# Gated layer's slot pass: selection matrices rebuilt on chip instead of stored to DRAM and reloaded

A Trainium2 kernel in raw Bass, reviewed for correctness before it was run.

## The reference

~~~python
import numpy as np
import jax
import jax.numpy as jnp
def _softmax(x, axis=-1):
    return jax.nn.softmax(x, axis=axis)
def _gelu(x):
    return jax.nn.gelu(x, approximate=True)
def _silu(x):
    return jax.nn.silu(x)
def _sigmoid(x):
    return jax.nn.sigmoid(x)
def _layernorm(x, axis=-1, eps=1e-05):
    m = jnp.mean(x, axis=axis, keepdims=True)
    v = jnp.var(x, axis=axis, keepdims=True)
    return (x - m) / jnp.sqrt(v + eps)
def _scatter_add(tgt, idx, src, axis=0):
    return tgt.at[idx].add(src)
def _segment_sum(src, seg, n):
    return jax.ops.segment_sum(src, seg, n)
kernel_name = 'mk_gnn_resnorm_d4_gnn_r16_336a2b'
def setup_inputs(seed: int=0):
    np.random.seed(seed)
    _w = jnp.asarray
    def _rec_inputs():
        import jax
        import jax.numpy as jnp
        _gk = jax.random.key(seed)
        x = -0.000202 + 1 * jax.random.normal(jax.random.fold_in(_gk, 1), (6250, 64), jnp.float32)
        _s = jax.random.randint(jax.random.fold_in(_gk, 2), (100000,), 0, 6250, jnp.int32)
        _d = jax.random.randint(jax.random.fold_in(_gk, 3), (100000,), 0, 6250, jnp.int32)
        _loop = jnp.arange(6250, dtype=jnp.int32)
        src = jnp.concatenate([_s, _d, _loop])
        dst = jnp.concatenate([_d, _s, _loop])
        _o = jnp.argsort(dst, stable=True)
        src = src[_o]
        dst = dst[_o]
        edge_attr_64 = -9.77346e-05 + 0.999888 * jax.random.normal(jax.random.fold_in(_gk, 12), (206250, 64), jnp.float32)
        return (x, src, dst, edge_attr_64)
    x, src, dst, edge_attr_64 = _rec_inputs()
    def _L0_gnn_setup():
        import jax, jax.numpy as jnp
        import numpy as np
        NUM_NODES = 6250
        NUM_HYPEREDGES = 12500
        NNZ = 75000
        IN_DIM = 64
        HID_DIM = 64
        OUT_DIM = 64
        def _hypergraph_conv(x, node_idx, edge_idx, D_inv, B_inv, W, b):
            xt = x @ W
            e = B_inv[:, None] * jax.ops.segment_sum(xt[node_idx], edge_idx, num_segments=NUM_HYPEREDGES)
            out = D_inv[:, None] * jax.ops.segment_sum(e[edge_idx], node_idx, num_segments=NUM_NODES)
            return out + b
        key = jax.random.key(seed)
        k1, k2, k3, k4, k5, k6, k7, k8 = jax.random.split(key, 8)
        x = jax.random.normal(k1, (NUM_NODES, IN_DIM), dtype=jnp.float32)
        node_idx = jax.random.randint(k2, (NNZ,), 0, NUM_NODES, dtype=jnp.int64)
        edge_idx = jax.random.randint(k3, (NNZ,), 0, NUM_HYPEREDGES, dtype=jnp.int64)
        hyperedge_index = jnp.stack([node_idx, edge_idx], axis=0)
        s1 = 1.0 / np.sqrt(IN_DIM)
        s2 = 1.0 / np.sqrt(HID_DIM)
        W1 = jax.random.uniform(k4, (IN_DIM, HID_DIM), jnp.float32, -s1, s1)
        b1 = jax.random.uniform(k5, (HID_DIM,), jnp.float32, -s1, s1)
        W2 = jax.random.uniform(k6, (HID_DIM, OUT_DIM), jnp.float32, -s2, s2)
        b2 = jax.random.uniform(k7, (OUT_DIM,), jnp.float32, -s2, s2)
        return {'x': x, 'hyperedge_index': hyperedge_index, 'W1': W1, 'b1': b1, 'W2': W2, 'b2': b2}
    _L0_gnn_all = _L0_gnn_setup()
    _L0_gnn_in = {k: v for k, v in _L0_gnn_all.items() if k in ('W1', 'b1', 'W2', 'b2')}
    del _L0_gnn_all
    def _L1_gnn_setup():
        import jax, jax.numpy as jnp
        import numpy as np
        N_NODES = 3125
        N_EDGES = 50000
        D = 64
        H = 128
        key = jax.random.key(seed)
        ks = jax.random.split(key, 8)
        s = 0.05
        return {'nodes': jax.random.normal(ks[0], (N_NODES, D), jnp.float32), 'edges': jax.random.normal(ks[1], (N_EDGES, D), jnp.float32), 'We1': jax.random.normal(ks[2], (3 * D, H), jnp.float32) * s, 'be1': jnp.zeros((H,), jnp.float32), 'We2': jax.random.normal(ks[3], (H, D), jnp.float32) * s, 'be2': jnp.zeros((D,), jnp.float32), 'Wn1': jax.random.normal(ks[4], (2 * D, H), jnp.float32) * s, 'bn1': jnp.zeros((H,), jnp.float32), 'Wn2': jax.random.normal(ks[5], (H, D), jnp.float32) * s, 'bn2': jnp.zeros((D,), jnp.float32), 'senders': jax.random.randint(ks[6], (N_EDGES,), 0, N_NODES, jnp.int32), 'receivers': jax.random.randint(ks[7], (N_EDGES,), 0, N_NODES, jnp.int32)}
    _L1_gnn_all = _L1_gnn_setup()
    _L1_gnn_in = {k: v for k, v in _L1_gnn_all.items() if k in ('We1', 'be1', 'We2', 'be2', 'Wn1', 'bn1', 'Wn2', 'bn2')}
    del _L1_gnn_all
    def _L2_gnn_setup():
        import jax, jax.numpy as jnp
        import numpy as np
        N_NODES = 6250
        key = jax.random.key(seed)
        ks = jax.random.split(key, 11)
        d_in, d_out = (64, 64)
        n_edges = 100000
        x = jax.random.normal(ks[0], (N_NODES, d_in), dtype=jnp.float32)
        edge_index = jax.random.randint(ks[1], (2, n_edges), 0, N_NODES, dtype=jnp.int64)
        s = 1.0 / np.sqrt(d_in)
        return {'x': x, 'edge_index': edge_index, 'W_key': jax.random.normal(ks[2], (d_in, d_out), dtype=jnp.float32) * s, 'b_key': jax.random.normal(ks[3], (d_out,), dtype=jnp.float32) * s, 'W_query': jax.random.normal(ks[4], (d_in, d_out), dtype=jnp.float32) * s, 'b_query': jax.random.normal(ks[5], (d_out,), dtype=jnp.float32) * s, 'W_value': jax.random.normal(ks[6], (d_in, d_out), dtype=jnp.float32) * s, 'b_value': jax.random.normal(ks[7], (d_out,), dtype=jnp.float32) * s, 'W_skip': jax.random.normal(ks[8], (d_in, d_out), dtype=jnp.float32) * s, 'b_skip': jax.random.normal(ks[9], (d_out,), dtype=jnp.float32) * s}
    _L2_gnn_all = _L2_gnn_setup()
    _L2_gnn_in = {k: v for k, v in _L2_gnn_all.items() if k in ('W_key', 'b_key', 'W_query', 'b_query', 'W_value', 'b_value', 'W_skip', 'b_skip')}
    del _L2_gnn_all
    def _L3_gnn_setup():
        import jax, jax.numpy as jnp
        import numpy as np
        N_NODES = 12500
        EMBED_DIM = 64
        N_EDGES = 312500
        def _lightgcn_forward(x, edge_index):
            n = x.shape[0]
            loop = jnp.arange(n, dtype=edge_index.dtype)
            row = jnp.concatenate([edge_index[0], loop])
            col = jnp.concatenate([edge_index[1], loop])
            w = jnp.ones(row.shape[0], dtype=x.dtype)
            deg = jax.ops.segment_sum(w, row, num_segments=n)
            inv_deg = 1.0 / (deg + 1e-08)
            w = w * inv_deg[row]
            deg2 = jax.ops.segment_sum(w, row, num_segments=n)
            inv_sqrt = jnp.where(deg2 > 0, jax.lax.rsqrt(deg2 + 1e-08), 0.0)
            w = inv_sqrt[row] * w * inv_sqrt[col]
            h = jax.ops.segment_sum(w[:, None] * x[col], row, num_segments=n)
            return h
        key = jax.random.key(seed)
        k1, k2 = jax.random.split(key)
        x = jax.random.normal(k1, (N_NODES, EMBED_DIM), dtype=jnp.float32)
        edge_index = jax.random.randint(k2, (2, N_EDGES), 0, N_NODES, dtype=jnp.int64)
        return {'x': x, 'edge_index': edge_index}
    _L3_gnn_all = _L3_gnn_setup()
    _L3_gnn_in = {k: v for k, v in _L3_gnn_all.items() if k in ()}
    del _L3_gnn_all
    return {'x': x, 'src': src, 'dst': dst, 'edge_attr_64': edge_attr_64, 'L0_gnn_W1': _L0_gnn_in['W1'], 'L0_gnn_b1': _L0_gnn_in['b1'], 'L0_gnn_W2': _L0_gnn_in['W2'], 'L0_gnn_b2': _L0_gnn_in['b2'], 'L1_gnn_We1': _L1_gnn_in['We1'], 'L1_gnn_be1': _L1_gnn_in['be1'], 'L1_gnn_We2': _L1_gnn_in['We2'], 'L1_gnn_be2': _L1_gnn_in['be2'], 'L1_gnn_Wn1': _L1_gnn_in['Wn1'], 'L1_gnn_bn1': _L1_gnn_in['bn1'], 'L1_gnn_Wn2': _L1_gnn_in['Wn2'], 'L1_gnn_bn2': _L1_gnn_in['bn2'], 'L2_gnn_W_key': _L2_gnn_in['W_key'], 'L2_gnn_b_key': _L2_gnn_in['b_key'], 'L2_gnn_W_query': _L2_gnn_in['W_query'], 'L2_gnn_b_query': _L2_gnn_in['b_query'], 'L2_gnn_W_value': _L2_gnn_in['W_value'], 'L2_gnn_b_value': _L2_gnn_in['b_value'], 'L2_gnn_W_skip': _L2_gnn_in['W_skip'], 'L2_gnn_b_skip': _L2_gnn_in['b_skip']}
def reference(x, src, dst, edge_attr_64, L0_gnn_W1, L0_gnn_b1, L0_gnn_W2, L0_gnn_b2, L1_gnn_We1, L1_gnn_be1, L1_gnn_We2, L1_gnn_be2, L1_gnn_Wn1, L1_gnn_bn1, L1_gnn_Wn2, L1_gnn_bn2, L2_gnn_W_key, L2_gnn_b_key, L2_gnn_W_query, L2_gnn_b_query, L2_gnn_W_value, L2_gnn_b_value, L2_gnn_W_skip, L2_gnn_b_skip):
    import jax
    import jax.numpy as jnp
    def _L0_gnn_ref(x, hyperedge_index, W1, b1, W2, b2):
        import jax, jax.numpy as jnp
        import numpy as np
        NUM_NODES = 6250
        NUM_HYPEREDGES = 12500
        NNZ = 75000
        IN_DIM = 64
        HID_DIM = 64
        OUT_DIM = 64
        def _hypergraph_conv(x, node_idx, edge_idx, D_inv, B_inv, W, b):
            xt = x @ W
            e = B_inv[:, None] * jax.ops.segment_sum(xt[node_idx], edge_idx, num_segments=NUM_HYPEREDGES)
            out = D_inv[:, None] * jax.ops.segment_sum(e[edge_idx], node_idx, num_segments=NUM_NODES)
            return out + b
        node_idx = hyperedge_index[0]
        edge_idx = hyperedge_index[1]
        ones = jnp.ones((node_idx.shape[0],), dtype=x.dtype)
        D = jax.ops.segment_sum(ones, node_idx, num_segments=NUM_NODES)
        B = jax.ops.segment_sum(ones, edge_idx, num_segments=NUM_HYPEREDGES)
        D_inv = jnp.where(D > 0, 1.0 / D, 0.0)
        B_inv = jnp.where(B > 0, 1.0 / B, 0.0)
        h = jax.nn.relu(_hypergraph_conv(x, node_idx, edge_idx, D_inv, B_inv, W1, b1))
        y = _hypergraph_conv(h, node_idx, edge_idx, D_inv, B_inv, W2, b2)
        return y
    def _L1_gnn_ref(nodes, edges, We1, be1, We2, be2, Wn1, bn1, Wn2, bn2, senders, receivers):
        import jax, jax.numpy as jnp
        import numpy as np
        N_NODES = 3125
        N_EDGES = 50000
        D = 64
        H = 128
        edge_in = jnp.concatenate([edges, nodes[receivers], nodes[senders]], axis=-1)
        h = jax.nn.relu(edge_in @ We1 + be1)
        new_edges = h @ We2 + be2
        agg = jax.ops.segment_sum(new_edges, receivers, num_segments=nodes.shape[0])
        node_in = jnp.concatenate([agg, nodes], axis=-1)
        h2 = jax.nn.relu(node_in @ Wn1 + bn1)
        new_nodes = h2 @ Wn2 + bn2
        return new_nodes
    def _L2_gnn_ref(x, edge_index, W_key, b_key, W_query, b_query, W_value, b_value, W_skip, b_skip):
        import jax, jax.numpy as jnp
        import numpy as np
        N_NODES = 6250
        k = x @ W_key + b_key
        q = x @ W_query + b_query
        v = x @ W_value + b_value
        src = edge_index[0]
        dst = edge_index[1]
        gate = jax.nn.sigmoid(k[dst] + q[src])
        msg = gate * v[src]
        agg = jax.ops.segment_sum(msg, dst, num_segments=N_NODES)
        return agg + x @ W_skip + b_skip
    def _L3_gnn_ref(x, edge_index):
        import jax, jax.numpy as jnp
        import numpy as np
        N_NODES = 12500
        EMBED_DIM = 64
        N_EDGES = 312500
        def _lightgcn_forward(x, edge_index):
            n = x.shape[0]
            loop = jnp.arange(n, dtype=edge_index.dtype)
            row = jnp.concatenate([edge_index[0], loop])
            col = jnp.concatenate([edge_index[1], loop])
            w = jnp.ones(row.shape[0], dtype=x.dtype)
            deg = jax.ops.segment_sum(w, row, num_segments=n)
            inv_deg = 1.0 / (deg + 1e-08)
            w = w * inv_deg[row]
            deg2 = jax.ops.segment_sum(w, row, num_segments=n)
            inv_sqrt = jnp.where(deg2 > 0, jax.lax.rsqrt(deg2 + 1e-08), 0.0)
            w = inv_sqrt[row] * w * inv_sqrt[col]
            h = jax.ops.segment_sum(w[:, None] * x[col], row, num_segments=n)
            return h
        return _lightgcn_forward(x, edge_index)
    edge_index = jnp.stack([src, dst])
    x = _layernorm(x + _L0_gnn_ref(x, edge_index, L0_gnn_W1, L0_gnn_b1, L0_gnn_W2, L0_gnn_b2), axis=-1)
    x = _layernorm(x + _L1_gnn_ref(x, edge_attr_64, L1_gnn_We1, L1_gnn_be1, L1_gnn_We2, L1_gnn_be2, L1_gnn_Wn1, L1_gnn_bn1, L1_gnn_Wn2, L1_gnn_bn2, src, dst), axis=-1)
    x = _layernorm(x + _L2_gnn_ref(x, edge_index, L2_gnn_W_key, L2_gnn_b_key, L2_gnn_W_query, L2_gnn_b_query, L2_gnn_W_value, L2_gnn_b_value, L2_gnn_W_skip, L2_gnn_b_skip), axis=-1)
    x = _layernorm(x + _L3_gnn_ref(x, edge_index), axis=-1)
    return x
_drawn_inputs = setup_inputs
def setup_inputs(seed=0):
    import zlib
    import numpy as np
    out = dict(_drawn_inputs(seed))
    spreads = {'L1_gnn_be1': (0.0, 0.1),
     'L1_gnn_be2': (0.0, 0.1),
     'L1_gnn_bn1': (0.0, 0.304),
     'L1_gnn_bn2': (0.0, 0.1)}
    factors = {'edge_attr_64': 2.799, 'L0_gnn_W1': 47.009, 'L0_gnn_b1': 2.72, 'L2_gnn_b_skip': 4.83}
    for name, (base, spread) in spreads.items():
        noise = np.random.default_rng([zlib.crc32(name.encode()), seed]).standard_normal(out[name].shape)
        drawn = base * np.exp(spread * noise) if base else spread * noise
        out[name] = jnp.asarray(drawn.astype(out[name].dtype))
    for name, factor in factors.items():
        out[name] = (out[name] * factor).astype(out[name].dtype)
    return out
~~~

## The kernel before

This version passed the check below.

Parts that the change does not touch are left out, as marked.

~~~python
import concourse.bass as bass
from concourse import mybir
from contextlib import ExitStack
N = 6250
E = 206250
D = 64
H = 128
P = 128
NB = -(-N // P)
NP = NB * P
FULL = N // NB
REST = N - FULL * NB
GROUP = 7
STEPS = NB // GROUP
EP = 125
ET = E // EP
WT = 36
WE = WT * P
STRIDE = 10
SAMPLES = ET // STRIDE
EVEN = P - 16
SLOTS = P
FROWS = NB * NB * SLOTS
FCH = 4
FT = WT // FCH
LIVE = 4
PUTS = WT // LIVE
CH = 7
NC = NB // CH
HALVES = ((0, 4), (4, 7))
RING = 7
UNITS_P = 2 * NB
BANK_BLOCKS = ((0, 1), (2, 3), (4, 5), (6,))
NB4 = -(-NB // 4) * 4
RB = 3
RCH = RB * WT
CHUNKS_R = -(-NB // RB)
ZW = 448
PAIR = 2 * CH
HOTS = 3 * CH * P
EPS = 1e-5
DEG_EPS = 1e-8
def build(nc, x, src, dst, feat, W1, b1, W2, b2, We1, be1, We2, be2, Wn1, bn1, Wn2, bn2,
          Wk, bk, Wq, bq, Wv, bv, Ws, bs, out):
    f32 = mybir.dt.float32
    i32 = mybir.dt.int32
    u32 = mybir.dt.uint32
    bf16 = mybir.dt.bfloat16
    ARENA = 148 * 1024
    ALU = mybir.AluOpType
    ACT = mybir.ActivationFunctionType
    AX = mybir.AxisListType
    ctx = ExitStack()
    with ctx:
        def sb(name, shape, dt=f32):
            return ctx.enter_context(nc.sbuf_tensor(name, shape, dt))
        def sem(name):
            return ctx.enter_context(nc.semaphore(name))
        W_TAB = [D + 1, D + 1, D, D, H, D, D]
        tab = [nc.dram_tensor(f"tab{k}", (NP, w), f32, kind="Internal").ap()
               for k, w in enumerate([D + 1, D + 1, D, D, H, D, D])]
        tab_src = {4: nc.dram_tensor("tab_l1_src", (NP, H), f32, kind="Internal").ap(),
                   5: nc.dram_tensor("tab_l2_src", (NP, H), f32, kind="Internal").ap()}
        acc = [nc.dram_tensor(f"acc{k}", (NP + P, w), f32, kind="Internal").ap() for k, w in enumerate(W_TAB)]
        cnt_t = nc.dram_tensor("cnt_t", (NC, P, NB * CH * P), bf16, kind="Internal").ap()
        cnt_s = nc.dram_tensor("cnt_s", (NB, P, NB * P), bf16, kind="Internal").ap()
        deg_rows = nc.dram_tensor("deg_rows", (NP, 1), f32, kind="Internal").ap()
        feat_slot = nc.dram_tensor("feat_slot", (FROWS, D), f32, kind="Internal").ap()
        slot_rows = nc.dram_tensor("slot_rows", (NB, 2 * NB, P), bf16, kind="Internal").ap()
        hots = nc.dram_tensor("hots", (NB, NC, P, HOTS), bf16, kind="Internal").ap()
        arena = sb("arena", [P, ARENA // 4])
        taken = {}
        def carve(kb, n, dt=f32, parts=P):
            a = int(kb * 256)
            size = {f32: 4, i32: 4, bf16: 2}[dt] * n
            b = a + -(-size // 4)
            assert b * 4 <= ARENA, (kb, n)
            v = arena[0:parts, a:b]
            return v if dt is f32 else v.bitcast(dt)[:, 0:n]
        XA = sb("XA", [P, NB, D + 2])
        XR = XA[:, :, 0:D]
        AG = carve(26, NB * H)
        NW = carve(51, NB * H).rearrange("p (b f) -> p b f", b=NB)
        NV = carve(76, NB * H).rearrange("p (b f) -> p b f", b=NB)
        TB = carve(101, NB * (D + 1))
        SK = sb("SK", [P, NB, D])
        st = sb("st", [P, 8, NB])
        SUM, VAR, BDEG, DDEG, BINV, DINV, SCL, TMP = range(8)
# ... lines 89 to 106 left out
        XT = carve(114, NB * P)
        AT = carve(76, NB * P)
# ... lines 109 to 143 left out
        SD = sb("SD", [P, NB * 2 * NB], bf16)
# ... lines 145 to 174 left out
        psplit0 = carve(0, NB * 3 * (D + 1), bf16)
        hot_c = [carve(19 + 3.5 * c, PAIR * P, bf16) for c in range(NC)]
        ohs_c = [hot[:, 0:CH * P] for hot in hot_c]
        oht_c = [hot[:, CH * P:PAIR * P] for hot in hot_c]
        ctw = [carve(43.5 + 12.25 * i, NB * P, bf16) for i in range(2)]
        csw = [carve(68 + 12.25 * i, NB * P, bf16) for i in range(2)]
# ... lines 181 to 184 left out
        ND = carve(68, CH * (D + 1))
        XTc = carve(81, CH * P)
        Fc = carve(85, CH * D)
        ptab = carve(76, NB * D)
        ysum3 = ysum.rearrange("p (b f) -> p b f", b=NB)
        ND3 = ND.rearrange("p (b f) -> p b f", b=CH)
        y0 = sb("y0", [P, 3 * H])
        ystage = sb("ystage", [P, H])
        pnum1 = sb("pnum1", [P, 1])
        qsplit = carve(0, NB * 3 * H, bf16)
        dsplit = carve(36.75, NB * 3 * H, bf16)
        dtab = carve(73.5, NB * H)
        qtab = carve(98, NB * H)
        hots_c = [carve(73.5 + 5.25 * c, HOTS, bf16) for c in range(NC)]
        sel_c = [hot[:, 0:PAIR * P] for hot in hots_c]
        selS = [sel[:, 0:CH * P] for sel in sel_c]
        selT = [sel[:, CH * P:PAIR * P] for sel in sel_c]
        sumT = [hot[:, PAIR * P:HOTS] for hot in hots_c]
        fslot = [carve(110.25 + 1.75 * c, CH * D) for c in range(NC)]
        hid = [carve(122.5 + 10.5 * i, 3 * CH * P) for i in range(2)]
        hid3 = [carve(122.5 + 5.25 * i, 3 * CH * D) for i in range(3)]
        upper3 = [h.bitcast(bf16).rearrange("p (n two) -> p n two", two=2)[:, :, 1] for h in hid3]
        upper = [h.bitcast(bf16).rearrange("p (n two) -> p n two", two=2)[:, :, 1] for h in hid]
        fT = [carve(143.5 + 2 * i, 4 * P) for i in range(2)]
        PAIRS = (0, 2, 4, 5)
        pair_of = [0, 0, 1, 1, 2, 2, 3]
        half_of = [0, 1, 0, 1, 0, 1, 1]
        place_of = [4, 0, 5, 1, 6, 2, 3]
        PS = ctx.enter_context(nc.psum_tensor("PS", [P, 8 * 512], f32))
        weights_in = sem("weights_in")
# ... lines 215 to 295 left out
        deg_made = sem("deg_made")
        deg_in = sem("deg_in")
        fast_step = sem("fast_step")
        gen_step = sem("gen_step")
        y_stored = sem("y_stored")
        splits_hi = sem("splits_hi")
        splits_res = sem("splits_res")
        splits_mid = sem("splits_mid")
        splits_lo = sem("splits_lo")
        tabs_in = [sem(f"tabs_in{i}") for i in range(2)]
        slot_in = [sem(f"slot_in{c}") for c in range(NC)]
        sel_made = sem("sel_made")
        hots_stored = sem("hots_stored")
        sum4_made = sem("sum4_made")
        fT_made = sem("fT_made")
        fT_kept = sem("fT_kept")
        pre_made = sem("pre_made")
        pre_free = sem("pre_free")
        gate_made = sem("gate_made")
        msg_res = sem("msg_res")
        msg_lo = sem("msg_lo")
        agg_made = sem("agg_made")
        za_kept = sem("za_kept")
        zb_kept = sem("zb_kept")
        y_step = sem("y_step")
# ... lines 321 to 337 left out
        WEIGHTS = 16 * 25
        LIN = ["l0a", "l0b", "l1pq", "l1h", "l2"]
        UNITS = {"l0a": 7, "l0b": 7, "l1pq": 13, "l1h": 7, "l2": 13}
        units_before = {name: sum(UNITS[j] for j in LIN[:n]) for n, name in enumerate(LIN)}
        turns_before = {name: STEPS * n for n, name in enumerate(LIN)}
        def unit_blocks(name, u):
            n = -(-NB // UNITS[name])
            return range(u * n, min(NB, u * n + n))
        def units_of_step(name, i):
            return [u for u in range(UNITS[name]) if unit_blocks(name, u)[-1] // GROUP == i]
        CHUNKS = -(-NB // 4)
        def chunk_nodes(c):
            return slice(c * 4 * P, min(NB, c * 4 + 4) * P)
        PRODUCTS = [1, 2, 3, 6]
        SOURCES = [1, 3, 6]
        TAB_STORES = [16, 32, 48, 64, 32, 64, 80]
        ON_V = (2, 5)
        ON_A = tuple(c for c in range(NC) if c not in ON_V)
        SLOT_PASSES = [4, 5]
        TURNS = {4: 2, 5: 3}
        FAST = list(range(7))
        GB = NB * NC
        GENERAL = [k for k in range(7) if k not in FAST] or list(range(7))
        OWN_STEPS = [4, 4, 4, 4, 7, 5, 4]
        TILES = {k: ET * sum(j < k for j in GENERAL) for k in range(7)}
        DONE = {k: sum(j < k for j in GENERAL) + 1 for k in range(7)}
        VSTEPS = {k: ET * sum(OWN_STEPS[j] for j in GENERAL if j < k) for k in range(7)}
        BY_DST = [True, False, True, False, True, True, False]
        nodes = lambda ap: ap.rearrange("(p b) f -> p (b f)", p=P)
        def later(w, c, n):
            return not isinstance(w, int) or w * NC + c >= n
        def load_windows(eng, of, to):
            eng.wait_ge(start_ready, 1)
            for w in range(NB):
                first = eng.value_load(start_i[0:1, w:w + 1], min_val=0, max_val=E - WE)
                eng.dma_start(to[:, w * WT:(w + 1) * WT], of[bass.ds(first, WE)].rearrange("(p t) -> p t", p=P))\
                    .then_inc(window_in, 16)
        def wait_cs(eng, w, c):
# ... lines 376 to 379 left out
        def unit_slot(q):
            return slice(q % 3 * 1024, q % 3 * 1024 + CH * P)
        def chunk_of(o):
            return slice(o * CH, (o + 1) * CH)
        def blocks(eng, body, turns=2):
            if turns == 3:
                for w in range(4):
                    body(w, w % 3, first=w == 0)
                with eng.Fori(1, (NB - 1) // 3) as i:
                    for r in range(3):
                        body(i * 3 + (r + 1), (r + 1) % 3)
                return
            body(0, 0, first=True)
            body(1, 1)
# ... lines 394 to 398 left out
        def _(sp):
# ... lines 400 to 433 left out
            for i in range(NC):
                rows = FROWS // NC * D // P // ZW
                z = feat_slot[i * (FROWS // NC):(i + 1) * (FROWS // NC), :].rearrange("(p r a) f -> p r (a f)", p=P, r=rows)
                sp.dma_start(z, zero[:, :].rearrange("p (a f) -> p a f", a=1).to_broadcast((P, rows, ZW)))\
                    .then_inc(filled[int(i > 0)], 16)
            sp.wait_ge(rows_kept, NB)
            sp.dma_start(slot_rows.rearrange("w k s -> k w s"), rowsT.rearrange("k (w s) -> k w s", w=NB))\
                .then_inc(rows_stored, 16)
            def store_counts(w, odd, first=False):
                sp.wait_ge(ct_kept, w * NC + NC)
                sp.dma_start(cnt_t[:, :, bass.ds(w * CH * P, CH * P)].rearrange("c p n -> p c n"),
                             ctw[odd].rearrange("p (c n) -> p c n", c=NC)).then_inc(cnt_stored[odd], 16)
                wait_cs(sp, w, ON_A[-1])
                wait_cs(sp, w, ON_V[-1])
                sp.dma_start(cnt_s[bass.ds(w, 1), :, :].rearrange("a p n -> p (a n)"), csw[odd]).then_inc(cnt_stored[odd], 16)
            blocks(sp, store_counts)
            sp.wait_ge(cnt_stored[0], 32 * (NB - NB // 2))
# ... lines 451 to 453 left out
            def load_counts(k):
                first = PRODUCTS.index(k) * UNITS_P
                for u in range(UNITS_P):
# ... lines 457 to 463 left out
                    sp.dma_start(ring[u % RING][:, 0:(hi - lo) * CH * P], of).then_inc(ring_in[u % RING], 16)
                    if k == 1 and u == 2 * CH:
                        turn_degrees()
            def turn_degrees():
# ... lines 468 to 476 left out
            def product(k):
                sp.wait_ge(tab_stored, TAB_STORES[k])
                sp.dma_start(ptab.rearrange("p (b f) -> p b f", b=NB), tab[k].rearrange("(b p) f -> p b f", p=P)).then_inc(ptab_in, 16)
                load_counts(k)
            def slots(k):
                m = SLOT_PASSES.index(k)
                w_ = W_TAB[k]
                sp.wait_ge(tab_stored, TAB_STORES[k])
                sp.dma_start(dtab[:, 0:NB * w_].rearrange("p (b f) -> p b f", b=NB), tab[k].rearrange("(b p) f -> p b f", p=P))\
                    .then_inc(tabs_in[0], 16)
                sp.dma_start(qtab, nodes(tab_src[k])).then_inc(tabs_in[1], 16)
                sp.wait_ge(splits_lo, 2 * NC * (m + 1))
                def load_hots(w, between=None):
                    for c in range(NC):
                        if not isinstance(w, int) or w > 0:
                            sp.wait_ge(agg_made, w * NC + (GB + c + 1 - NC))
                        sp.dma_start(hots_c[c], hots[bass.ds(w, 1), c, :, :].rearrange("a p n -> p (a n)")).then_inc(slot_in[c], 16)
                        if between is not None and c == 4:
                            store(between)
                def store_hots(w, c, made):
                    sp.wait_ge(sel_made, made)
                    sp.nop(nofuse=True)
                    sp.dma_start(hots[bass.ds(w, 1), c, :, :].rearrange("a p n -> p (a n)"), hots_c[c]).then_inc(hots_stored, 16)
                def load(w, between=None):
                    if k == 5:
                        return load_hots(w, between)
                    for c in range(NC):
                        if not isinstance(w, int) or w > 0:
                            store_hots(w - 1, c, w * NC + (c + 1 - NC))
                            sp.wait_ge(pre_made, w * NC + (m * GB + c + 1 - NC))
                            sp.nop(nofuse=True)
                            sp.wait_ge(hots_stored, w * (NC * 16) + (c + 1 - NC) * 16)
                            sp.nop(nofuse=True)
                        rows = slot_rows[bass.ds(w, 1), c * PAIR:(c + 1) * PAIR, :]
                        sp.dma_start(sel_c[c], rows.rearrange("a k s -> a (k s)").to_broadcast((P, PAIR * P))).then_inc(slot_in[c], 16)
                        if k == 4:
                            if c == 0:
                                for i in range(LIVE):
                                    sp.wait_ge(feat_put[i], w * (PUTS * 16) + PUTS * 16)
                            fs = feat_slot.rearrange("(w p b) f -> w p (b f)", w=NB, p=P)
                            sp.dma_start(fslot[c], fs[bass.ds(w, 1), :, c * CH * D:(c + 1) * CH * D].rearrange("a p n -> p (a n)"))\
                                .then_inc(slot_in[c], 16)
                        if between is not None and c == 4:
                            store(between)
                def store(w):
                    sp.wait_ge(zb_kept, w + (m * NB + 1))
                    sp.dma_start(acc[k][bass.ds(w * P, P), :], ystage[:, 0:w_]).then_inc(y_stored, 16)
                load(0)
                load(1)
                with sp.Fori(2, NB) as w:
                    load(w, w - 2)
                store(NB - 2)
                if k == 4:
                    for c in range(NC):
                        store_hots(NB - 1, c, NB * NC - NC + c + 1)
                    sp.wait_ge(hots_stored, NB * NC * 16)
                store(NB - 1)
                sp.wait_ge(y_stored, 16 * NB * (m + 1))
                sp.dma_start(AG[:, 0:NB * w_], nodes(acc[k][0:NP, :])).then_inc(agg_in, 16)
            def general(k):
                w = W_TAB[k]
                sp.wait_ge(tab_stored_g if k < 4 else tab_stored, TAB_STORES[k])
                z = acc[k].rearrange("(r p) f -> p r f", p=P)
                sp.dma_start(z, zero[:, 0:w].rearrange("p (a w) -> p a w", a=1).to_broadcast((P, NB + 1, w)))\
                    .then_inc(zeroed, 16)
                sp.dma_start(isrc, src.rearrange("(p t) -> p t", p=EP)).then_inc(edges2_in, 16)
                sp.dma_start(idst, dst.rearrange("(p t) -> p t", p=EP)).then_inc(edges2_in, 16)
                if k == 4:
# ... lines 545 to 586 left out
        def _(pool):
# ... lines 588 to 606 left out
            def general(k):
                w = W_TAB[k]
                pool.wait_ge(tab_stored_g if k < 4 else tab_stored, TAB_STORES[k])
                idx = lambda c: bass.IndirectOffsetOnAxis(ap=gcol[:, c:c + 1].bitcast(u32), axis=0)
                pool.wait_ge(zeroed, 16 * k + 16)
                pool.memset(mark[:, k:k + 1], 0.0).then_inc(tile_done, 1)
                with pool.Fori(0, ET) as t:
                    pool.wait_ge(cols, t + (TILES[k] + 1))
                    pool.nop(nofuse=True)
                    if k in (4, 5):
                        pool.indirect_dma_start(msg[:, 0:w], None, tab[k], idx(0)).then_inc(gathered[k], 16)
# ... lines 618 to 621 left out
                    pool.wait_ge(tot_ready, t + (TILES[k] + 1))
                    pool.nop(nofuse=True)
                    pool.indirect_dma_start(acc[k], bass.IndirectOffsetOnAxis(ap=sidx[:, 0:1].bitcast(u32), axis=0),
                                            tot[:, 0:w], None, compute_op=ALU.add).then_inc(added[k], 16)
                    pool.wait_ge(added[k], 16 * t + 16)
                    pool.nop(nofuse=True)
                    pool.memset(mark[:, k:k + 1], 0.0).then_inc(tile_done, 1)
            def last_parts():
                n = CH * W_TAB[5]
                def body(w, odd, first=False):
                    for c in range(NC):
                        i = (c + odd) % 3
                        pool.wait_ge(msg_res, w * NC + (GB + c + 1))
                        pool.tensor_tensor(hid3[i][:, 2 * n:3 * n], hid3[i][:, n:2 * n], upper3[i][:, n:2 * n], ALU.subtract)\
                            .then_inc(msg_lo, 1)
# ... lines 637 to 679 left out
            def fetch_rows(w, odd):
                pool.wait_ge(srow_made, w + 1)
                if not isinstance(w, int) or w >= 2:
                    for i in range(LIVE):
                        pool.wait_ge(feat_put[i], w * (PUTS * 16) - PUTS * 16)
                pool.dma_start(sidx_p[odd][:, :], sidx_w[:, bass.ds(w * WT, WT)]).then_inc(sidx_kept, 16)
            def put_features(w, odd, more=True):
                for c in range(FCH):
# ... lines 688 to 729 left out
        def _(pe):
# ... lines 731 to 889 left out
            def make_counts():
                def counts(w, c, first):
                    pe.wait_ge(hot_made, w * NC + (c + 1))
                    for q, one, two, made in ((2 * c, oht_c[c], ohs_c[c], ct_made), (2 * c + 1, ohs_c[c], oht_c[c], cs_made)):
# ... lines 894 to 902 left out
                        for j in range(CH):
                            cut = slice(j * P, (j + 1) * P)
                            last = nc.tensor.matmul(to[:, cut], one[:, cut], two[:, cut], start=True, stop=True)
                        last.then_inc(made, 1)
                def add_rows(w, c, odd):
                    wait_cs(pe, w, c)
# ... lines 909 to 926 left out
            def turn_chunk(c):
                if not isinstance(c, int) or c > 0:
                    pe.wait_ge(xT_copied, c)
                pe.wait_ge(nd_made, c + 1)
# ... lines 931 to 934 left out
            def hidden_chunk(c):
                if not isinstance(c, int) or c > 0:
                    pe.wait_ge(lin_kept, c)
                pe.wait_ge(xT_copied, c + 1)
# ... lines 939 to 942 left out
            def by_source(k):
                n, m, w3 = PRODUCTS.index(k), SOURCES.index(k), 3 * W_TAB[k]
                table = (0, 2, 3)[m]
                def chunk(o, first=False):
                    for i in range(CH):
                        if first:
                            pe.wait_ge(split_made, table * NC + i + 1)
                        for h, (lo, hi) in enumerate(HALVES):
                            u = 2 * i + h
                            pe.wait_ge(ring_in[u % RING], o * 32 + 16 * (n * 2 * CH + u // RING + 1))
                            for bank, js in enumerate(BANK_BLOCKS):
                                if u == 0 and (m > 0 or not first):
                                    pe.wait_ge(bank_kept, o * 4 + (4 * NC * m - 3 + bank))
                                for j in js:
                                    at = bank * 512 + (j - js[0]) * w3
                                    for w in range(lo, hi):
                                        of = (w - lo) * CH * P + j * P
                                        last = nc.tensor.matmul(PS[:, at:at + w3], ring[u % RING][:, of:of + P],
                                                                esplit[:, (i * CH + w) * w3:(i * CH + w + 1) * w3],
                                                                start=u == 0 and j == js[0] and w == lo,
                                                                stop=u == 2 * CH - 1 and j == js[-1] and w == hi - 1,
                                                                skip_group_check=True)
                                if u == 2 * CH - 1 and bank < 3:
                                    last.then_inc(bank_made, 1)
                            last.then_inc(ring_used, 1)
                        if k == 1 and not first:
                            if i == 2:
                                turn_chunk(o - 1)
# ... lines 971 to 975 left out
            def by_target():
                n, w3 = 1, 3 * D
                def group(g, first=False):
                    for i in range(CH):
# ... lines 980 to 983 left out
                        for h, (lo, hi) in enumerate(HALVES):
                            u = 2 * i + h
                            pe.wait_ge(ring_in[u % RING], g * 32 + 16 * (n * 2 * CH + u // RING + 1))
                            for c in range(lo, hi):
                                if first and i == 0:
                                    pe.wait_ge(split_made, NC + c + 1)
                                for j in range(CH):
# ... lines 991 to 1007 left out
            def slots(k):
# ... lines 1009 to 1013 left out
                def transpose_features(w, c, odd):
                    if k != 4:
                        return
                    at = 2048 + (c + odd) % 2 * 512
                    pe.wait_ge(slot_in[c], 32 * w + 32)
                    if later(w, c, 2):
                        pe.wait_ge(fT_kept, w * NC + (c - 1))
                    for n, j in enumerate(PAIRS):
                        last = nc.tensor.transpose(PS[:, at + n * P:at + (n + 1) * P], fslot[c][:, j * D:(j + 2) * D], ident[:, :])
                    last.then_inc(fT_made, 1)
                def meet(w, c, odd):
                    i = (c + odd) % turns
                    at = i * 1024
                    if k == 4:
                        pe.wait_ge(sel_made, w * NC + (c + 1))
                    else:
                        pe.wait_ge(slot_in[c], 16 * w + (32 * NB + 16))
                    if later(w, c, turns):
                        pe.wait_ge(pre_free, w * NC + (m * GB + c + 1 - turns))
                    if k == 4:
                        pe.wait_ge(fT_kept, w * NC + (c + 1))
                    for j in range(CH):
                        cut = slice(j * P, (j + 1) * P)
                        b = c * CH + j
                        to = at + (place_of[j] if k == 4 else j) * P
                        for s in range(3):
                            last = nc.tensor.matmul(PS[:, to:to + P], selS[c][:, cut],
                                                    qsplit[:, (b * 3 + s) * H:(b * 3 + s + 1) * H],
                                                    start=s == 0 and (k != 4 or j < 2), stop=False, skip_group_check=True)
                        for s in range(3):
                            last = nc.tensor.matmul(PS[:, to:to + w_], selT[c][:, cut],
                                                    dsplit[:, bass.ds(w * (3 * w_) + s * w_, w_)],
                                                    start=False, stop=k != 4 and s == 2, skip_group_check=True)
                    if k == 4:
                        for j in range(CH):
# ... lines 1049 to 1053 left out
                def add_up(w, c, odd):
                    half = int(c >= 4)
                    if c in (0, 4) and (m > 0 or later(w, 0, 1)):
                        pe.wait_ge(zb_kept if half else za_kept, w + m * NB)
                    pe.wait_ge(msg_lo, w * NC + (m * GB + c + 1))
                    parts = upper_[(c + odd) % turns][:, 0:3 * CH * w_].rearrange("p (s j f) -> p s j f", s=3, j=CH)
                    o = PS[:, 3072 + half * 512:3072 + half * 512 + 3 * w_].rearrange("p (s f) -> p s f", s=3)
                    for j in range(CH):
                        last = nc.tensor.matmul(o, sumT[c][:, j * P:(j + 1) * P], parts[:, :, place_of[j] if k == 4 else j, :],
                                                start=c in (0, 4) and j == 0, stop=c in (3, 6) and j == CH - 1)
                    last.then_inc(agg_made, 1)
                def body(w, odd, first=False):
                    for c in range(NC):
# ... lines 1067 to 1108 left out
        def _(act):
# ... lines 1110 to 1115 left out
            def linear(name, to=None):
                copy_turned(name, 0, D + 1)
                for i in range(STEPS):
                    if i + 1 < STEPS:
                        copy_turned(name, i + 1, D + 1)
                    if to is None:
                        continue
                    for u in units_of_step(name, i):
# ... lines 1124 to 1272 left out
            def slots(k):
# ... lines 1274 to 1296 left out
                def messages(w, c, odd):
                    i = (c + odd) % turns
                    at = i * 1024
                    n = CH * w_
                    act.wait_ge(pre_made, w * NC + (m * GB + c + 1))
                    if later(w, c, turns):
                        act.wait_ge(agg_made, w * NC + (m * GB + c + 1 - turns))
                    if k == 4:
                        nc.scalar.activation(hid_[i][:, 0:n], PS[:, at:at + CH * P], ACT.Relu).then_inc(pre_free, 1)
# ... lines 1306 to 1309 left out
                def first_part(w):
                    if m > 0 or later(w, 0, 1):
                        act.wait_ge(zb_kept, w + m * NB)
                    act.wait_ge(agg_made, w * NC + (m * GB + 4))
                    nc.scalar.activation(y0[:, 0:3 * w_], PS[:, 3072:3072 + 3 * w_], ACT.Copy).then_inc(za_kept, 1)
                def body(w, odd, first=False):
# ... lines 1316 to 1357 left out
        def _(dve):
# ... lines 1359 to 1363 left out
            V = nc.vector
# ... lines 1365 to 1478 left out
            def place_edges():
                dve.wait_ge(const_ready, 17)
                dve.wait_ge(window_in, 32 * NB)
                TS, STT, TT = V.tensor_scalar, V.scalar_tensor_tensor, V.tensor_tensor
# ... lines 1483 to 1636 left out
            def layer0():
# ... lines 1638 to 1662 left out
                def finish(g):
                    y = ysum3[:, chunk_of(g), 0:D]
                    return lambda: split_rest(2, y, e2, g), lambda: split_third(2, y, e2, g)
                for w in range(NB):
                    dve.wait_ge(ring_used, UNITS_P + 2 * (w + 1))
# ... lines 1668 to 1670 left out
                    if w % CH == CH - 1:
                        dve.wait_ge(y_kept, NB + w + 1)
                        y = ysum3[:, chunk_of(g), 0:D]
                        V.tensor_tensor(y, y, per_chunk(BINV, g), ALU.mult).then_inc(grp_made, 1)
                    if g > 0 and w % CH == 1:
                        split_rest(2, ysum3[:, chunk_of(g - 1), 0:D], e2, g - 1)
                    if g > 0 and w % CH == 3:
                        split_third(2, ysum3[:, chunk_of(g - 1), 0:D], e2, g - 1)
                split_rest(2, ysum3[:, chunk_of(NC - 1), 0:D], e2, NC - 1)
# ... lines 1680 to 1723 left out
            def slots(k):
# ... lines 1725 to 1728 left out
                for i, (tb, sp_, wd) in enumerate(((dtab, dsplit, w_), (qtab, qsplit, H))):
                    t3 = tb[:, 0:NB * wd].rearrange("p (b f) -> p b f", b=NB)
                    s3 = sp_[:, 0:NB * 3 * wd].rearrange("p (b s f) -> p b s f", b=NB, s=3)
                    with dve.Fori(0, NC) as c:
                        at = bass.ds(c * CH, CH)
                        dve.wait_ge(splits_hi, c + (1 + NC * (2 * m + i)))
                        V.tensor_tensor(t3[:, at, :], t3[:, at, :], s3[:, at, 0, :], ALU.subtract).then_inc(splits_res, 1)
                    with dve.Fori(0, NC) as c:
                        at = bass.ds(c * CH, CH)
                        dve.wait_ge(splits_mid, c + (1 + NC * (2 * m + i)))
                        V.tensor_tensor(s3[:, at, 2, :], t3[:, at, :], s3[:, at, 1, :], ALU.subtract).then_inc(splits_lo, 1)
                def select_rows(w, c):
                    dve.wait_ge(slot_in[c], 32 * w + 32)
                    V.tensor_scalar(sel_c[c], sel_c[c], pnum1[:, 0:1], None, ALU.is_equal)
                def select_sums(w, c):
                    if later(w, 0, 1):
                        dve.wait_ge(agg_made, w * NC + (c + 1 - NC))
                    if c == 0:
                        if later(w, 0, 1):
                            dve.wait_ge(sel_made, w * NC)
                        V.tensor_copy(sum4.rearrange("p (c j a) -> p c j a", c=NC, a=4),
                                      SD[:, bass.ds(w * (2 * NB), 2 * NB)].rearrange("p (c k j a) -> p c k j a", c=NC, k=2, a=1)
                                      [:, :, 1, :, :].to_broadcast((P, NC, CH, 4))).then_inc(sum4_made, 1)
                        dve.wait_ge(sum4_made, w + 1)
                    V.tensor_tensor(sumT[c].rearrange("p (b s a) -> p b s a", b=CH, a=4),
                                    sum4[:, c * CH * 4:(c + 1) * CH * 4].rearrange("p (b s a) -> p b s a", s=1, a=4)
                                    .to_broadcast((P, CH, P // 4, 4)),
                                    iota1[:, :].rearrange("p (b s a) -> p b s a", b=1, a=4).to_broadcast((P, CH, P // 4, 4)),
                                    ALU.is_equal).then_inc(sel_made, 1)
                def gate(w, c, odd):
                    if k == 4:
                        return
                    i = (c + odd) % turns
                    pre3 = PS[:, i * 1024:i * 1024 + CH * P].rearrange("p (j f) -> p j f", j=CH)
                    h3 = hid_[i][:, 0:CH * D].rearrange("p (j f) -> p j f", j=CH)
                    dve.wait_ge(gate_made, w * NC + (c + 1))
                    V.tensor_tensor(h3, h3, pre3[:, :, D:H], ALU.mult).then_inc(pre_free, 1)
                def residual(w, c, odd):
                    i = (c + odd) % turns
                    n = CH * w_
                    dve.wait_ge(pre_free, w * NC + (m * GB + c + 1))
                    V.tensor_tensor(hid_[i][:, n:2 * n], hid_[i][:, 0:n], upper_[i][:, 0:n], ALU.subtract).then_inc(msg_res, 1)
                def last_part(w, c, odd):
                    if k == 5:
                        return
                    i = (c + odd) % 2
                    n = CH * w_
                    dve.wait_ge(msg_res, w * NC + (m * GB + c + 1))
                    V.tensor_tensor(hid[i][:, 2 * n:3 * n], hid[i][:, n:2 * n], upper[i][:, n:2 * n], ALU.subtract)\
                        .then_inc(msg_lo, 1)
                def second_part(w):
                    if later(w, 0, 1):
                        dve.wait_ge(y_stored, 16 * w + 16 * m * NB)
                    dve.wait_ge(agg_made, w * NC + (m * GB + NC))
                    dve.wait_ge(za_kept, w + (m * NB + 1))
                    n = w * 2 + (m * 2 * NB)
                    V.tensor_tensor(y0[:, 0:3 * w_], y0[:, 0:3 * w_], PS[:, 3584:3584 + 3 * w_], ALU.add).then_inc(y_step, 1)
                    dve.wait_ge(y_step, n + 1)
                    V.tensor_tensor(y0[:, w_:2 * w_], y0[:, w_:2 * w_], y0[:, 2 * w_:3 * w_], ALU.add).then_inc(y_step, 1)
                    dve.wait_ge(y_step, n + 2)
                    V.tensor_tensor(ystage[:, 0:w_], y0[:, 0:w_], y0[:, w_:2 * w_], ALU.add).then_inc(zb_kept, 1)
                def body(w, odd, first=False):
                    for c in range(NC):
                        old = (w, c - 2, odd) if c >= 2 else None if first else (w - 1, NC + c - 2, (odd - 1) % turns)
                        if old:
                            gate(*old)
                        if k == 4:
                            select_rows(w, c)
                        if old:
                            residual(*old)
                        if k == 4:
                            select_sums(w, c)
                        if old:
                            last_part(*old)
                        if c == 4 and not first:
                            second_part(w - 1)
                blocks(dve, body, turns)
                for c in range(NC - 2, NC):
                    gate(NB - 1, c, 0)
                    residual(NB - 1, c, 0)
                    last_part(NB - 1, c, 0)
                second_part(NB - 1)
                dve.wait_ge(agg_in, 16 * (m + 1))
            def fast_or_general(k):
# ... lines 1813 to 1823 left out
            def sums(w):
                return AG[:, 0:NB * w].rearrange("p (b f) -> p b f", b=NB)
            dve.wait_ge(pool_const, 10)
            count_blocks()
# ... lines 1828 to 1855 left out
            def keys_and_skips(at, o):
                V.tensor_copy(NW[:, at, 0:D], o[:, :, 0:D])
                return V.tensor_tensor(XR[:, at, :], XR[:, at, :], o[:, :, D:H], ALU.add)
            units("l2", keys_and_skips)
            dve.wait_ge(lin_kept_q, 2 * UNITS["l1pq"])
# ... lines 1861 to 1879 left out
_INS = ['x', 'src', 'dst', 'edge_attr_64', 'L0_gnn_W1', 'L0_gnn_b1', 'L0_gnn_W2', 'L0_gnn_b2',
# ... lines 1881 to 1883 left out
_OUTS = [((N, D), 'float32')]
def kernel(**inputs):
# ... lines 1886 to 1891 left out
    for name in _INS:
        a = _np.ascontiguousarray(inputs[name])
        arrays[f"in_{name}_dram"] = a
        args.append(nc.dram_tensor(f"in_{name}_dram", a.shape, _mybir.dt.from_np(a.dtype), kind="ExternalInput").ap())
    for i, (shape, dtype) in enumerate(_OUTS):
        dt = _mybir.dt.from_np(_np.dtype(dtype))
        args.append(nc.dram_tensor(f"out_{i}_dram", shape, dt, kind="ExternalOutput").ap())
# ... lines 1899 to 1902 left out
~~~

## The change

Both slot passes (k = 4 and k = 5) use the same one-hot selection matrices. Until now pass 4 stored them to a DRAM buffer `hots` and pass 5 read them back. The change drops that buffer with its stores, reloads and semaphore. Pass 5 now loads the broadcast `slot_rows`, as pass 4 does, and lets the Vector engine make `sel_c` and `sumT` again. `sel_c` and `sumT` become separate carvings of the arena, and the semaphore counts are shifted by the pass number m.

~~~diff
--- before.py
+++ after.py
@@ -36,9 +36,8 @@
 RCH = RB * WT
 CHUNKS_R = -(-NB // RB)
 ZW = 448
 PAIR = 2 * CH
-HOTS = 3 * CH * P
 EPS = 1e-5
 DEG_EPS = 1e-8
 def build(nc, x, src, dst, feat, W1, b1, W2, b2, We1, be1, We2, be2, Wn1, bn1, Wn2, bn2,
           Wk, bk, Wq, bq, Wv, bv, Ws, bs, out):
@@ -66,9 +65,8 @@
         cnt_s = nc.dram_tensor("cnt_s", (NB, P, NB * P), bf16, kind="Internal").ap()
         deg_rows = nc.dram_tensor("deg_rows", (NP, 1), f32, kind="Internal").ap()
         feat_slot = nc.dram_tensor("feat_slot", (FROWS, D), f32, kind="Internal").ap()
         slot_rows = nc.dram_tensor("slot_rows", (NB, 2 * NB, P), bf16, kind="Internal").ap()
-        hots = nc.dram_tensor("hots", (NB, NC, P, HOTS), bf16, kind="Internal").ap()
         arena = sb("arena", [P, ARENA // 4])
         taken = {}
         def carve(kb, n, dt=f32, parts=P):
             a = int(kb * 256)
@@ -194,13 +192,12 @@
         qsplit = carve(0, NB * 3 * H, bf16)
         dsplit = carve(36.75, NB * 3 * H, bf16)
         dtab = carve(73.5, NB * H)
         qtab = carve(98, NB * H)
-        hots_c = [carve(73.5 + 5.25 * c, HOTS, bf16) for c in range(NC)]
-        sel_c = [hot[:, 0:PAIR * P] for hot in hots_c]
+        sel_c = [carve(73.5 + 3.5 * c, PAIR * P, bf16) for c in range(NC)]
         selS = [sel[:, 0:CH * P] for sel in sel_c]
         selT = [sel[:, CH * P:PAIR * P] for sel in sel_c]
-        sumT = [hot[:, PAIR * P:HOTS] for hot in hots_c]
+        sumT = [carve(98 + 1.75 * c, CH * P, bf16) for c in range(NC)]
         fslot = [carve(110.25 + 1.75 * c, CH * D) for c in range(NC)]
         hid = [carve(122.5 + 10.5 * i, 3 * CH * P) for i in range(2)]
         hid3 = [carve(122.5 + 5.25 * i, 3 * CH * D) for i in range(3)]
         upper3 = [h.bitcast(bf16).rearrange("p (n two) -> p n two", two=2)[:, :, 1] for h in hid3]
@@ -304,9 +301,8 @@
         splits_lo = sem("splits_lo")
         tabs_in = [sem(f"tabs_in{i}") for i in range(2)]
         slot_in = [sem(f"slot_in{c}") for c in range(NC)]
         sel_made = sem("sel_made")
-        hots_stored = sem("hots_stored")
         sum4_made = sem("sum4_made")
         fT_made = sem("fT_made")
         fT_kept = sem("fT_kept")
         pre_made = sem("pre_made")
@@ -485,29 +481,12 @@
                 sp.dma_start(dtab[:, 0:NB * w_].rearrange("p (b f) -> p b f", b=NB), tab[k].rearrange("(b p) f -> p b f", p=P))\
                     .then_inc(tabs_in[0], 16)
                 sp.dma_start(qtab, nodes(tab_src[k])).then_inc(tabs_in[1], 16)
                 sp.wait_ge(splits_lo, 2 * NC * (m + 1))
-                def load_hots(w, between=None):
+                def load(w, between=None):
                     for c in range(NC):
                         if not isinstance(w, int) or w > 0:
-                            sp.wait_ge(agg_made, w * NC + (GB + c + 1 - NC))
-                        sp.dma_start(hots_c[c], hots[bass.ds(w, 1), c, :, :].rearrange("a p n -> p (a n)")).then_inc(slot_in[c], 16)
-                        if between is not None and c == 4:
-                            store(between)
-                def store_hots(w, c, made):
-                    sp.wait_ge(sel_made, made)
-                    sp.nop(nofuse=True)
-                    sp.dma_start(hots[bass.ds(w, 1), c, :, :].rearrange("a p n -> p (a n)"), hots_c[c]).then_inc(hots_stored, 16)
-                def load(w, between=None):
-                    if k == 5:
-                        return load_hots(w, between)
-                    for c in range(NC):
-                        if not isinstance(w, int) or w > 0:
-                            store_hots(w - 1, c, w * NC + (c + 1 - NC))
                             sp.wait_ge(pre_made, w * NC + (m * GB + c + 1 - NC))
-                            sp.nop(nofuse=True)
-                            sp.wait_ge(hots_stored, w * (NC * 16) + (c + 1 - NC) * 16)
-                            sp.nop(nofuse=True)
                         rows = slot_rows[bass.ds(w, 1), c * PAIR:(c + 1) * PAIR, :]
                         sp.dma_start(sel_c[c], rows.rearrange("a k s -> a (k s)").to_broadcast((P, PAIR * P))).then_inc(slot_in[c], 16)
                         if k == 4:
                             if c == 0:
@@ -525,12 +504,8 @@
                 load(1)
                 with sp.Fori(2, NB) as w:
                     load(w, w - 2)
                 store(NB - 2)
-                if k == 4:
-                    for c in range(NC):
-                        store_hots(NB - 1, c, NB * NC - NC + c + 1)
-                    sp.wait_ge(hots_stored, NB * NC * 16)
                 store(NB - 1)
                 sp.wait_ge(y_stored, 16 * NB * (m + 1))
                 sp.dma_start(AG[:, 0:NB * w_], nodes(acc[k][0:NP, :])).then_inc(agg_in, 16)
             def general(k):
@@ -1024,11 +999,9 @@
                 def meet(w, c, odd):
                     i = (c + odd) % turns
                     at = i * 1024
                     if k == 4:
-                        pe.wait_ge(sel_made, w * NC + (c + 1))
-                    else:
-                        pe.wait_ge(slot_in[c], 16 * w + (32 * NB + 16))
+                        pe.wait_ge(sel_made, w * NC + (m * GB + c + 1))
                     if later(w, c, turns):
                         pe.wait_ge(pre_free, w * NC + (m * GB + c + 1 - turns))
                     if k == 4:
                         pe.wait_ge(fT_kept, w * NC + (c + 1))
@@ -1737,20 +1710,20 @@
                         at = bass.ds(c * CH, CH)
                         dve.wait_ge(splits_mid, c + (1 + NC * (2 * m + i)))
                         V.tensor_tensor(s3[:, at, 2, :], t3[:, at, :], s3[:, at, 1, :], ALU.subtract).then_inc(splits_lo, 1)
                 def select_rows(w, c):
-                    dve.wait_ge(slot_in[c], 32 * w + 32)
+                    dve.wait_ge(slot_in[c], 32 * w + 32 if k == 4 else 16 * w + (32 * NB + 16))
                     V.tensor_scalar(sel_c[c], sel_c[c], pnum1[:, 0:1], None, ALU.is_equal)
                 def select_sums(w, c):
                     if later(w, 0, 1):
-                        dve.wait_ge(agg_made, w * NC + (c + 1 - NC))
+                        dve.wait_ge(agg_made, w * NC + (m * GB + c + 1 - NC))
                     if c == 0:
-                        if later(w, 0, 1):
-                            dve.wait_ge(sel_made, w * NC)
+                        if m > 0 or later(w, 0, 1):
+                            dve.wait_ge(sel_made, w * NC + m * GB)
                         V.tensor_copy(sum4.rearrange("p (c j a) -> p c j a", c=NC, a=4),
                                       SD[:, bass.ds(w * (2 * NB), 2 * NB)].rearrange("p (c k j a) -> p c k j a", c=NC, k=2, a=1)
                                       [:, :, 1, :, :].to_broadcast((P, NC, CH, 4))).then_inc(sum4_made, 1)
-                        dve.wait_ge(sum4_made, w + 1)
+                        dve.wait_ge(sum4_made, w + (m * NB + 1))
                     V.tensor_tensor(sumT[c].rearrange("p (b s a) -> p b s a", b=CH, a=4),
                                     sum4[:, c * CH * 4:(c + 1) * CH * 4].rearrange("p (b s a) -> p b s a", s=1, a=4)
                                     .to_broadcast((P, CH, P // 4, 4)),
                                     iota1[:, :].rearrange("p (b s a) -> p b s a", b=1, a=4).to_broadcast((P, CH, P // 4, 4)),
@@ -1791,14 +1764,12 @@
                     for c in range(NC):
                         old = (w, c - 2, odd) if c >= 2 else None if first else (w - 1, NC + c - 2, (odd - 1) % turns)
                         if old:
                             gate(*old)
-                        if k == 4:
-                            select_rows(w, c)
+                        select_rows(w, c)
                         if old:
                             residual(*old)
-                        if k == 4:
-                            select_sums(w, c)
+                        select_sums(w, c)
                         if old:
                             last_part(*old)
                         if c == 4 and not first:
                             second_part(w - 1)
~~~

## The check

The check is the build for the chip, then a run in the instruction-level simulator with its race detector on. The run must end, and the outputs must be finite and agree with the reference within bounds. The ways it can end:

A. it passes
B. a data race: two accesses to the same memory (SBUF, PSUM or DRAM) that nothing orders, a PSUM bank conflict among them
C. a semaphore race: a wait that different increments can meet, or an increment or clear that is not ordered with a wait and can change what the wait sees
D. deadlock or hang: instructions wait on each other for ever, whether the build finds the cycle, the simulator stops, or the run times out
E. NaN or inf turns up in an output or on the way
F. wrong values: finite, but they differ from the reference by more than the check allows
G. a read of memory that was never written or still holds another tile's data, or an access out of bounds
H. the build refuses the kernel: no space, an operand or instruction that the hardware rules do not allow, or a check of the builder such as low-precision accumulation
I. the chip stops the program with an error

## The review, before the run

**Arena.** `sel_c` takes 7 × 3.5 KB, 73.5 to 98. `sumT` takes 7 × 1.75 KB, 98 to 110.25. `fslot` starts at 110.25. The total span equals that of the old `hots_c`, so no new neighbour is touched. `sel_c` lies over `dtab` and `sumT` over `qtab`. SP starts the row loads after `sp.wait_ge(splits_lo, 2 * NC * (m + 1))`. The Vector engine writes `sumT[c]` only after `select_rows` has waited on those loads. Safe.

**`slot_in[c]`.** Pass 4 adds 32 per window, 32·49 = 1568 in all. Pass 5 adds 16 per window, since the `fslot` load stays under `if k == 4`. The DVE wait `16 * w + (32 * NB + 16)` matches.

**`sel_made`, `sum4_made`, `agg_made`.** Pass 4 leaves 343, 49 and 343. The new offsets `m * GB` and `m * NB` fit these. At m = 1, w = 0 the `sel_made` wait is for 343, already reached. Nothing here waits for a count that cannot come.

**`sumT` in pass 5.** DVE writes it at (w, c) after `agg_made` shows that `add_up(w-1, c)` has ended. PE reads it in `add_up(w, c)` after `msg_lo`. That follows `msg_res` from `residual(w, c)`, which DVE issues two chunks later than `select_sums(w, c)`. Ordered, even without `sel_made`.

**`sel_c` in pass 4.** DMA, then `slot_in`, then DVE in place, then `sel_made`, then PE, then `pre_made`, then the next DMA. With the stores gone, `pre_made` alone covers reuse. Safe.

**`sel_c` in pass 5: least trust.** `meet` now reads:

`if k == 4:`
`    pe.wait_ge(sel_made, w * NC + (m * GB + c + 1))`

The old `else` with `pe.wait_ge(slot_in[c], ...)` is gone, but the guard stayed. The term `m * GB` is always 0 under that guard, so the wait was evidently meant for both passes. In pass 5 `meet` waits neither for the load nor for the compare.

The remaining wait is `pre_free`, behind `later(w, c, turns)` with turns = 3. For w = 0 and c = 0, 1, 2 it is absent. PE can start once the split tables are ready, and that same event releases SP's load into `sel_c[0]`. The Trainium skill's page "DMA: Bandwidth & Descriptors" puts a fixed cost of about 2 µs on a transfer, so PE would read `selS[0]` while it still holds `dtab` residuals. The DMA write and the in-place `is_equal` follow, and neither is ordered with the read.

Later chunks are no better. `pre_free` for c − 3 comes from `gate(c-3)`, which DVE issues in slot c − 1, before `select_rows(w, c)`. It says nothing about the rows of chunk c. `msg_lo` in `add_up` covers older chunks only.

The error spreads. `pre_made` now rises without the load or the compare having finished. SP's `sp.wait_ge(pre_made, w * NC + (m * GB + c + 1 - NC))` may then issue window 1's load into `sel_c[0]` while window 0's is in flight or DVE is comparing in place. Two transfers would also share `slot_in[0]`. The first conflict is still the PE read against the DMA or DVE write.

**Other outcomes.** Nothing blocks for ever, because a wait was lost and none was added that cannot be met. The stale bytes read as bf16 could give huge or wrong values, but the race detector should speak at the first load. The lines hidden at the start of PE's `slots` could hold a wait on the tables. They could hardly order every chunk's selection, since the version before needed the per-chunk wait in `meet`.

**Numerics.** The compare and the matmuls are those of pass 4. Nothing new.

A 3%, B 87%, C 3%, D 1%, E 2%, F 2%, G 1%, H 1%, I 0%.

Forecast: B.

## The result

The version produced NaN or inf.

~~~text
NonfiniteError: unnamed has 1 nonfinite elements, 0.01220703125%
~~~

## The repair

A later version passed the same check. Against the failing version:

~~~diff
--- before.py
+++ after.py
@@ -993,20 +993,19 @@
                     pe.wait_ge(slot_in[c], 32 * w + 32)
                     if later(w, c, 2):
                         pe.wait_ge(fT_kept, w * NC + (c - 1))
                     for n, j in enumerate(PAIRS):
                         last = nc.tensor.transpose(PS[:, at + n * P:at + (n + 1) * P], fslot[c][:, j * D:(j + 2) * D], ident[:, :])
                     last.then_inc(fT_made, 1)
                 def meet(w, c, odd):
                     i = (c + odd) % turns
                     at = i * 1024
-                    if k == 4:
-                        pe.wait_ge(sel_made, w * NC + (m * GB + c + 1))
+                    pe.wait_ge(sel_made, w * NC + (m * GB + c + 1))
                     if later(w, c, turns):
                         pe.wait_ge(pre_free, w * NC + (m * GB + c + 1 - turns))
                     if k == 4:
                         pe.wait_ge(fT_kept, w * NC + (c + 1))
                     for j in range(CH):
                         cut = slice(j * P, (j + 1) * P)
                         b = c * CH + j
                         to = at + (place_of[j] if k == 4 else j) * P
                         for s in range(3):
~~~

## Why

**The fault.** In pass 5, `meet` on the Tensor engine reads `selS[c]` and `selT[c]` with no wait for the load or the compare that makes them. The change removed the pass-5 branch:

`pe.wait_ge(slot_in[c], 16 * w + (32 * NB + 16))`

Its replacement, `pe.wait_ge(sel_made, w * NC + (m * GB + c + 1))`, was left under `if k == 4:`. There m is 0, so the new term `m * GB` never takes effect. The old wait could not simply have stayed: `slot_in` now announces raw rows, which `select_rows` must still compare in place.

**What is read.** In pass 5, `w_` is `W_TAB[5]`, which is 64. The table `dtab` fills 73.5 to 85.75 KB, and `sel_c[0]` to `sel_c[2]` lie wholly inside it. After the splits, `dtab` holds fp32 residuals, because the last subtraction writes only `s3[:, at, 2, :]`.

SP sends the first rows only after `sp.wait_ge(splits_lo, 2 * NC * (m + 1))`. For w = 0 and c = 0, 1, 2 the `pre_free` wait is absent, since `turns` is 3 there. The lines shown let the matmuls run over residuals viewed as bf16. Half of those elements are low halves of fp32 words, whose upper bits become a bf16 exponent.

**How this fits the message.** 0.01220703125% is 1 in 8192, and 8192 is 128 × 64. That is the size of the `selT` product, `PS[:, to:to + w_]`. The `selS` product has 128 × 128 elements.

A single bad element fits a sum of finite but huge terms that overflowed.

The bits agree. If the first part is the upper bf16 of the value, the residual has at most 16 significant bits. Bit 7 of the word is then zero, and the low half's exponent field is never 255. It can reach 254 if the first part is truncated, or 252 if it is rounded to nearest, which gives weights up to about 2^127 or 2^125. This step is reasoning, not run.

`ystage` also has 128 × 64 elements. It is computed only after all seven chunks of a window have been loaded and compared, so it fits less well.

**Why no race was reported first.** A race needs both accesses. An overflow needs only the early read. If the matmul ran before the row transfer, the number check could speak first. The output shown does not state the order.

**The repair.** It takes the `sel_made` wait out of the guard. In pass 5 chunk (0, 0) waits for 344, one above the 343 left by pass 4. The increment is on `select_sums`, which the Vector engine issues after `select_rows`, and `select_rows` waits for `slot_in[c]`. Load, compare and read are therefore in order.

SP's reuse wait on `pre_made` becomes meaningful again too, since a finished `meet` now implies a finished load and compare. This is a cure and does not merely silence the check: it restores the missing order, and the later version, which differs in this alone, passed.

The new carvings, the removed `hots` buffer and the offsets `m * GB` and `m * NB` in `select_sums` were not at fault. They all remain in the passing version.

**Not settled.** The message names neither instruction nor chunk. The start of the Tensor engine's `slots` is left out. Later chunks may lie over bytes from other phases.

## On a chip

It would do harm on a chip: the Tensor engine would multiply by leftover bytes or half-prepared rows, giving wrong or infinite sums that depend on timing. This rests on the code and on the Trainium skill's page "DMA: Bandwidth & Descriptors", by which only the full completion count shows that the data has landed. No chip run is shown.

## The review in hindsight

The review named the cause, down to the guard that stayed and the PE read of `dtab` residuals, but chose another letter. The step that went wrong is "the race detector should speak at the first load". It took for granted that the conflict would be reported before the numbers were judged.

By its own order of events the matmul comes first, and the conflicting DMA or DVE write comes later. A race needs the second access; a nonfinite sum needs only the first.

It also wrote that stale bytes "could give huge or wrong values" and then gave E 2%. Two lines could have raised that before any run. `sel_c` is carved as bf16 over `dtab`, which is fp32, so every other element is the low half of a word. In such a half, mantissa bits serve as the exponent, and some weights can be huge. With 128 terms per sum, overflow was possible before any conflicting write.

The semaphore counts, the carvings and the order for `sumT` were judged rightly, and the passing version keeps all of them.

## What to carry to other kernels

When a buffer's producer changes from a plain load to a load followed by an in-place step, check that every reader waits on the last step in every pass. A pass offset inside a guard that allows only pass 0 is a sign that a wait does not reach the pass it was written for. When bf16 data lies over old fp32 words, an early read can give huge weights and overflow, so a missing wait can show as inf before any race is reported.
